# A change to a kernel

A Trainium2 kernel in raw Bass. Each change is traced through the code before it is run; then its result is given, and at the end why.

## The inputs

The reference program's inputs, by name, type and shape:

~~~text
L0_attn_u: float32 [8, 256, 128]
L0_attn_W_in1: float32 [644, 128]
L0_attn_A_log: float32 [4]
L0_attn_conv_w: float32 [384, 384, 4]
L0_attn_conv_b: float32 [384]
L0_attn_prelu_a: float32 []
L0_attn_W_in2: float32 [256, 128]
L0_attn_W_in3: float32 [128, 256]
L0_attn_ln_g: float32 [256]
L0_attn_ln_b: float32 [256]
L0_ffn_wq: float32 [128, 128]
L0_ffn_wk: float32 [128, 128]
L0_ffn_wv: float32 [128, 128]
L0_ffn_wo: float32 [128, 128]
L0_ffn_w_router: float32 [128, 8]
L0_ffn_wg: float32 [8, 128, 384]
L0_ffn_wu: float32 [8, 128, 384]
L0_ffn_wd: float32 [8, 384, 128]
L0_ffn_g1: float32 [128]
L0_ffn_g2: float32 [128]
L0_c: float32 [8, 128]
L0_wmod: float32 [128, 768]
~~~

## The kernel

This version passes the check below. Parts that the changes do not touch are left out, as marked.

~~~python
import concourse.bass as bass
from concourse import mybir
from contextlib import ExitStack
F = mybir.dt.float32
R = mybir.dt.float32r
ALU = mybir.AluOpType
ACT = mybir.ActivationFunctionType
B, L, D = 8, 256, 128
T = L // 128
DI = 2 * D
NS = 64
NH = 4
HP = DI // NH
CH = DI + 2 * NS
CB = CH // 128
KS = 4
AH, AD = 16, 8
NG = 4
NJ = AH // NG
MROW = 3 * AD
E, HID = 8, 384
HB = HID // 128
LN_EPS, RMS_EPS = 1e-5, 1e-6
NEG = -1e30
GA, SBM, CBM, GB = range(4)
DMA = 16
class Signal:
    def __init__(self, sem, per, back=0):
        self.sem, self.per, self.credit = sem, per, per * back
    def at(self, b, n):
        return b * self.per + (self.credit + n)
def apart(eng, parted):
# ... lines 33 to 53 stand in the diff
        CWH = sb("CWH", [128, CB, KS, CH], R)
        CWL = sb("CWL", [128, CB, KS, CH], R)
        in_w = top.enter_context(nc.semaphore("in_w"))
        in_wd = top.enter_context(nc.semaphore("in_wd"))
        P = [top.enter_context(nc.psum_tensor(f"bank{i}", [128, 512], F)) for i in range(8)]
        with ExitStack() as kept:
            def ks(name, shape, dt=F):
                return sb(name, shape, dt, kept)
            HT = ks("HT", [128, B * L])
            U2 = ks("U2", [128, B * T, DI])
# ... lines 64 to 275 stand in the diff
                        last = pe.matmul(P[3][:, m * B:(m + 1) * B], WMOD[:, m * D:(m + 1) * D], SIL[:],
                                         start=True, stop=True)
                    last.then_inc(mod_ps, 1)
                    pe.wait_ge(silb_done, 1)
                    for b in range(B):
                        if b >= 4:
# ... lines 282 to 288 stand in the diff
                        for n in range(4):
                            last = pe.transpose(P[0][:, n * 128:(n + 1) * 128], XN[:, n, :], IDENT)
                        last.then_inc(ht_ps.sem, 1)
                        pe.wait_ge(ht_ev.sem, ht_ev.at(g, 2))
                        pe.wait_ge(dt_ev.sem, dt_ev.at(g - 1, 1))
# ... lines 294 to 296 left out
                        last.then_inc(dt_ps.sem, 1)
                        for n in range(2):
# ... lines 299 to 311 stand in the diff
                def signal(name, per, back=0):
                    return Signal(main.enter_context(nc.semaphore(name)), per, back)
                def start(eng, *signals):
                    for s in signals:
                        eng.sem_inc(s.sem, s.credit)
# ... lines 317 to 383 left out
                PT = ms("PT", [128, NJ, NG, 3 * 128])
# ... lines 385 to 387 left out
                OT = ms("OT", [128, T, D])
# ... lines 389 to 407 left out
                pv_ev = signal("pv_ev", 2, 1)
                ot_ps = signal("ot_ps", 1, 1)
# ... lines 410 to 423 stand in the diff
                            if stage in stages and stage + step in steps:
                                steps[stage + step](r + SHIFT[stage], (odd + SHIFT[stage]) % 2)
                    one(-1, 1, "A")
                    one(0, 0, "AB")
                    with eng.Fori(0, (B - 2) // 2) as i:
                        one(i * 2 + 1, 1, "ABC")
                        one(i * 2 + 2, 0, "ABC")
                    one(B - 1, 1, "BC")
                    one(B, 0, "C")
                QKT, SC, MAXT, PR, PV, OVT, OTT, PROJ = 0, 4, 16, (17, 20, 24, 28), (23, 27, 31), 32, 34, 35
                USES = 36
                def c_bank(n):
                    return P[5 + n % 3]
# ... lines 437 to 461 left out
                def _(pe):
# ... lines 463 to 510 left out
                    def b_seg(b, p):
                        for t in range(T):
# ... lines 513 to 518 stand in the diff
                                      start=True, stop=True).then_inc(seg_ps.sem, 1)
                    def b_st(b, p):
# ... lines 521 to 557 left out
                            last = pe.transpose(P[2][:, t * 128:(t + 1) * 128], HX[p][:, t, :], IDENT)
                        last.then_inc(hxt_ps.sem, 1)
# ... lines 560 to 566 stand in the diff
                        for n in range(4):
# ... lines 568 to 575 left out
                    def c_s(part):
                        def step(b, p):
# ... lines 578 to 580 left out
                            for n in (2 * part, 2 * part + 1):
# ... lines 582 to 585 left out
                                for i, g in enumerate(gs):
                                    rows = slice(32 * j, 32 * j + 32)
# ... lines 588 to 640 left out
                    def c_o(b, p):
# ... lines 642 to 646 left out
                        last.then_inc(ot_ps.sem, 1)
# ... lines 648 to 657 stand in the diff
                                **{f"Cs{i}": c_s(i) for i in range(6)}, "Cm": c_m,
# ... lines 659 to 661 left out
                def _(act):
                    start(act, conv_ev, xt_ev, seg_ev, st_ev, hnt_ev, hxt_ev, qkv_ev, qkt_a, mt_ev, p_ev,
                          ot_ev)
                    def a_x(b, p):
# ... lines 666 to 670 left out
                    def conv(c):
                        def step(b, p):
                            act.wait_ge(conv_ps.sem, conv_ps.at(b, c + 1))
                            act.wait_ge(conv_out.sem, conv_out.at(b - 1, c + 1))
                            nc.scalar.activation(CV[:, c, :], P[(c + 1) % 2][:, 0:L], ACT.Identity,
                                                 bias=CONVB[:, c:c + 1]).then_inc(conv_ev.sem, 1)
                        return step
# ... lines 678 to 745 left out
                    def c_p(j):
                        def step(b, p):
# ... lines 748 to 759 left out
                    def c_pv(u):
                        def step(b, p):
                            act.wait_ge(ov_ps.sem, ov_ps.at(b - 1, 2))
                            last_j = (1, 2, 4)[u]
                            act.wait_ge(pv_ps.sem, pv_ps.at(b, last_j))
                            nc.scalar.activation(OV[:, u:last_j, :].rearrange("p j l -> p (j l)"),
                                                 c_bank(PV[u])[:, 0:(last_j - u) * L], ACT.Copy
                                                 ).then_inc(ov_ev.sem, 1)
                        return step
                    def c_o(b, p):
                        act.wait_ge(ot_ps.sem, ot_ps.at(b, 1))
# ... lines 771 to 777 stand in the diff
                                 **{f"Cpv{u}": c_pv(u) for u in range(3)}, "Co": c_o})
                @block.vector
                def _(dve):
# ... lines 781 to 784 left out
                    nc.vector.memset(XBL[1][:, :, 0:KS - 1].bitcast(F), 0.0).then_inc(zeroed, 1)
                    nc.vector.memset(V9[:, :, :, AD:AD + 1], 1.0)
                    nc.vector.memset(V9[:, :, :, AD + 1:32], 0.0).then_inc(zeroed, 1)
# ... lines 788 to 790 left out
                    nc.vector.memset(PT[:, 0, 0, 0:1], 0.0).then_inc(zeroed, 1)
# ... lines 792 to 795 left out
                    def a_x(b, p):
# ... lines 797 to 801 left out
                    def conv(c):
                        def step(b, p):
                            dve.wait_ge(conv_ev.sem, conv_ev.at(b, c + 1))
                            dve.wait_ge(conv_out.sem, conv_out.at(b, c))
                            nc.vector.tensor_scalar(PM[:], CV[:, c, :], 0.0, PRELU[:, 0:1], ALU.min,
                                                    ALU.mult).then_inc(conv_neg.sem, 1)
                            dve.wait_ge(conv_neg.sem, conv_neg.at(b, c + 1))
                            nc.vector.scalar_tensor_tensor(out=XC[p][:, c, :], in0=CV[:, c, :], scalar=0.0,
                                                           in1=PM[:], op0=ALU.max, op1=ALU.add
                                                           ).then_inc(conv_out.sem, 1)
                        return step
# ... lines 813 to 940 left out
                    def c_ov(b, p):
                        for t in range(T):
# ... lines 943 to 945 left out
                            nc.vector.reciprocal(rec, o[:, :, :, AD]).then_inc(pv_r.sem, 1)
# ... lines 947 to 949 left out
                            nc.vector.tensor_tensor(O[:, t].rearrange("p (g j) d -> p g j d", j=NJ),
                                                    o[:, :, :, 0:AD],
                                                    rec.unsqueeze(3).to_broadcast([128, NG, NJ, AD]),
                                                    ALU.mult).then_inc(pv_ev.sem, 1)
                    def c_o(b, p):
                        dve.wait_ge(wo_ps.sem, wo_ps.at(b, 1))
# ... lines 956 to 962 stand in the diff
                                 "Co": c_o})
# ... lines 964 to 969 stand in the diff
                                G[t][:], TRI.unsqueeze(1).to_broadcast([128, NH, 128]),
                                DA[:, steps_of(b * 2 + t, 1), :].rearrange("p t h -> p (t h)").unsqueeze(2)
                                .to_broadcast([128, NH, 128]), ALU.mult).then_inc(g_done.sem, 1)
                    def b_seg(b, p):
                        pool.wait_ge(cb_ev.sem, cb_ev.at(b, 1))
                        for t in range(T):
                            pool.wait_ge(seg_ev.sem, seg_ev.at(b, t + 1))
                            nc.gpsimd.tensor_tensor(EL[t][:], EL[t][:],
                                                    CBS[:, t, :].unsqueeze(1).to_broadcast([128, NH, 128]),
                                                    ALU.mult).then_inc(m_done.sem, 1)
# ... lines 980 to 986 left out
                    def power(done, ready, n):
                        def step(b, p):
                            pool.wait_ge(ready.sem, ready.at(b, n))
                            nc.gpsimd.tensor_tensor(RSB[:], VEB[:], HALF[:, 0:T], ALU.pow
                                                    ).then_inc(done.sem, 1)
# ... lines 992 to 1000 left out
                        def step(b, p):
                            for at, n in ((0, 2), (L, 3)):
                                pool.wait_ge(p_ev.sem, p_ev.at(b, 3 * j + n))
                                apart(pool, parted)
                                block = PT[:, j, :, at:at + 128]
                                nc.gpsimd.affine_select(out=block, in_=block, compare_op=ALU.is_ge, fill=0.0,
                                                        base=0, pattern=[[0, NG], [1, 128]],
                                                        channel_multiplier=-1).then_inc(p_sel.sem, 1)
# ... lines 1009 to 1029 left out
        with ExitStack() as moe:
# ... lines 1031 to 1080 left out
            def _(sp):
                start(sp, stored)
                with sp.Fori(0, B // 2) as g:
                    sp.wait_ge(res.sem, res.at(g, 3))
                    sp.dma_start(out[:, steps_of(g * 4, 4), :], RES[:]).then_inc(stored.sem, DMA)
                sp.wait_ge(stored.sem, stored.at(B // 2 - 1, DMA))
            @block.gpsimd
            def _(pool):
                for e in range(E):
                    last = nc.gpsimd.memset(RANK[:, e:e + 1], float(E - e))
# ... lines 1091 to 1097 stand in the diff
                    nc.gpsimd.tensor_tensor(WL[1][:, part], RAW[1][:, part], WH[1][:, part].bitcast(F),
                                            ALU.subtract).then_inc(w_lo_up, 1)
# ... lines 1100 to 1102 left out
            def _(act):
                def norm(g):
# ... lines 1105 to 1107 left out
                def turned(g):
                    act.wait_ge(xft_ps.sem, xft_ps.at(g, 1))
                    nc.scalar.activation(XFT[:], P[0][:], ACT.Copy, scale=G2[:, 0:1]).then_inc(xft_ev.sem, 1)
                    act.wait_ge(xft_ev.sem, xft_ev.at(g, 1))
                    nc.scalar.activation(XFH[:], XFT[:], ACT.Copy).then_inc(xf_hi.sem, 1)
# ... lines 1113 to 1137 left out
            def _(dve):
# ... lines 1139 to 1150 left out
                def turned(g):
                    dve.wait_ge(xf_hi.sem, xf_hi.at(g, 1))
                    nc.vector.tensor_tensor(XFL[:], XFT[:], XFH[:].bitcast(F), ALU.subtract
                                            ).then_inc(xf_lo.sem, 1)
# ... lines 1155 to 1234 left out
                for n, part in enumerate(PARTS):
                    dve.wait_ge(w_hi, 2 * n + 1)
                    nc.vector.tensor_tensor(WL[0][:, part], RAW[0][:, part], WH[0][:, part].bitcast(F),
                                            ALU.subtract).then_inc(w_lo_gate, 1)
# ... lines 1239 to 1245 left out
            def _(pe):
                def turned(g):
                    pe.wait_ge(xf_done.sem, xf_done.at(g, 1))
                    for n in range(NQ):
                        last = pe.transpose(P[0][:, n * 128:(n + 1) * 128], XF[:, n, :], IDENT)
                    last.then_inc(xft_ps.sem, 1)
                def logits(g):
# ... lines 1253 to 1259 stand in the diff
                    def down(e):
# ... lines 1261 to 1299 left out
def kernel(**inputs):
# ... lines 1301 to 1304 left out
    def rows(v):
        return np.ascontiguousarray(np.broadcast_to(v.reshape(1, -1), (128, v.size)))
    def cols(v):
        return np.ascontiguousarray(v.reshape(-1, 128).T)
    i = np.arange(128)
    const = np.concatenate([
# ... lines 1311 to 1313 left out
    angle = np.einsum("i,j->ij", np.arange(L, dtype=np.float32), freq)
    angle = np.concatenate([angle, angle], axis=-1)
# ... lines 1316 to 1351 stand in the diff
~~~

## The check

Each version is built for the chip and then run in the instruction-level simulator with its race detector on. The run must end, and the outputs must be finite and agree with the reference within bounds. A version can fail by a data race, a semaphore race, a deadlock, NaN or inf, wrong values, a read of memory that it has not written, or a refusal by the build. The simulator fills memory that was never written with NaN and refuses most reads of bytes that still belong to an earlier tile. The race detector takes semaphore waits and drains, with what follows from them, as order. Queue order serves between TensorE's matmuls and transposes, except in the row-tile case below; on another engine it does not order a compute instruction's write after an earlier compute instruction's read, whatever the distance. It also counts as data races, when nothing orders them, two engines on one PSUM bank and 32-partition quadrant, reads included; two matmuls from different row tiles of one tiling mode into one bank and quadrant; and two Pool instructions in which different Q7 cores both read or both write the same 16 partitions, the cores being counted from each operand's start partition. A wait on an engine's compute instruction covers its earlier compute instructions. Most reads of SBUF or PSUM bytes last written under another tensor's name are refused, padding included.

## Change 1, to the kernel above

~~~diff
--- before.py
+++ after.py
@@ -33,21 +33,36 @@
     eng.sem_inc(parted, 1)
 def steps_of(b, n, size=1):
     return slice(b * size, b * size + n) if isinstance(b, int) else bass.ds(b * size, n)
-def adaln_block(nc, x, cT, wmod, w1T, alog, convw, convb, prelu, w2T, w3T, lng, lnb, wqkv, wo, wr, wg, wu,
-                wd, g1, g2, const, rope, out):
+PACKS = (
+    (("cT", B), ("wmod", 6 * D)),
+    (("const", 640), ("w1T", CH + NH), ("w2T", DI), ("alog", NH), ("convb", CB), ("prelu", 1)),
+    (("lng", 2), ("lnb", 2), ("g1", 1), ("g2", 1), ("wr", E), ("wqkv", 3 * D), ("wo", D), ("w3T", 2 * D),
+     ("rope", 2 * T * AD)),
+)
+def adaln_block(nc, x, packs, convw, wg, wu, wd, out):
     top = ExitStack()
     with top:
         def sb(name, shape, dt=F, ctx=top):
             return ctx.enter_context(nc.sbuf_tensor(name, shape, dt))
         X = sb("X", [128, B * T, D])
         MB = sb("MB", [128, B, 4, D])
-        WR = sb("WR", [128, E])
-        CONST = sb("CONST", [128, 640])
+        def parts(tile, pack):
+            part, at = {}, 0
+            for name, width in pack:
+                part[name] = tile[:, at:at + width]
+                at += width
+            return part
+        PACK = [sb(f"PACK{i}", [128, sum(w for _, w in pack)]) for i, pack in enumerate(PACKS[1:], 1)]
+        part = {**parts(PACK[0], PACKS[1]), **parts(PACK[1], PACKS[2])}
+        CONST, W1, W2, ALOG = (part[n] for n in ("const", "w1T", "w2T", "alog"))
+        CONVB, PRELU, LNG, LNB, G1, G2 = (part[n] for n in ("convb", "prelu", "lng", "lnb", "g1", "g2"))
+        WR, WQKV, WO = (part[n] for n in ("wr", "wqkv", "wo"))
+        W3 = part["w3T"].rearrange("p (c d) -> p c d", c=2)
+        ROPE = part["rope"].rearrange("p (i t d) -> p i t d", i=2, t=T)
         IDENT, UP, TRI = CONST[:, 0:128], CONST[:, 128:256], CONST[:, 256:384]
         MASK = CONST[:, 384:640]
-        HALF = sb("HALF", [128, 4])
+        HALF = sb("HALF", [128, 16])
         H2 = sb("H2", [128, B * T, D])
-        G2 = sb("G2", [128, 1])
         with ExitStack() as after:
             RAW = [sb(f"RAW{i}", [128, E, HID], ctx=after) for i in range(2)]
             WD = sb("WD", [128, E, HB, D], ctx=after)
@@ -64,212 +79,139 @@
             DA = ks("DA", [128, B * T, NH])
             ECS = ks("ECS", [128, B * T, NH])
             EDE = ks("EDE", [128, B * T, NH])
-            W1 = ks("W1", [128, CH + NH])
-            W3 = ks("W3", [128, 2, D])
-            WQKV = ks("WQKV", [128, 3 * D])
-            WO = ks("WO", [128, D])
-            CONVB = ks("CONVB", [128, CB])
-            PRELU = ks("PRELU", [128, 1])
-            LNG = ks("LNG", [128, 2])
-            LNB = ks("LNB", [128, 2])
-            ROPE = ks("ROPE", [128, 2, T, AD])
+            NT = B * T * NH
+            DT = ks("DT", [128, NT])
             with ExitStack() as pre:
                 def ps(name, shape, dt=F):
                     return sb(name, shape, dt, pre)
                 def sem(name):
                     return pre.enter_context(nc.semaphore(name))
                 NGRP = B // 2
-                NT = B * T * NH
-                CT = ps("CT", [128, B])
-                WMOD = ps("WMOD", [128, 6 * D])
+                PACK0 = ps("PACK0", [128, sum(w for _, w in PACKS[0])])
+                part0 = parts(PACK0, PACKS[0])
+                CT, WMOD = part0["cT"], part0["wmod"]
                 SIL = ps("SIL", [128, B])
                 SILB = ps("SILB", [128, B, 128])
                 SA, CA = ps("SA", [128, B]), ps("CA", [128, B])
-                SIGN, MAG = ps("SIGN", [128, B, D]), ps("MAG", [128, B, D])
-                G1 = ps("G1", [128, 1])
-                W2 = ps("W2", [128, DI])
-                ALOG = ps("ALOG", [128, NH])
-                CW = ps("CW", [128, KS, CH])
-                STAT = ps("STAT", [128, 4, 6])
-                MV = ps("MV", [128, 4, 2])
-                VE, RS = ps("VE", [128, 4]), ps("RS", [128, 4])
+                CW = ps("CW", [128, CB, KS, CH])
+                STAT = ps("STAT", [128, B * T, 6])
+                MV = ps("MV", [128, B * T, 2])
+                VE, RS = ps("VE", [128, B * T]), ps("RS", [128, B * T])
                 XN = ps("XN", [128, 4, D])
                 HG = ps("HG", [128, 4, 128])
-                DT, EX, U1, LG, GAP, EQ = (ps(n, [128, NT]) for n in ("DT", "EX", "U1", "LG", "GAP", "EQ"))
-                in_small = sem("in_small")
+                in_pack = sem("in_pack")
+                in_x = [sem(f"in_x{i}") for i in range(2)]
+                in_conv = sem("in_conv")
                 parted = sem("parted")
-                in_x = sem("in_x")
-                in_conv = sem("in_conv")
                 half_set = sem("half_set")
                 silu_done = sem("silu_done")
                 silb_done = sem("silb_done")
                 mod_ps = sem("mod_ps")
                 mod_ev = sem("mod_ev")
-                mod_fix = sem("mod_fix")
+                mod_col = sem("mod_col")
                 conv_hi = sem("conv_hi")
-                conv_lo = sem("conv_lo")
-                norm = Signal(sem("norm"), 3)
-                root = Signal(sem("root"), 1)
+                stats = sem("stats")
+                root = sem("root")
                 xn_done = Signal(sem("xn_done"), 1)
-                ht_ps = Signal(sem("ht_ps"), 1, 1)
+                ht_ps = Signal(sem("ht_ps"), 1)
                 ht_ev = Signal(sem("ht_ev"), 2, 1)
                 ht_copy = Signal(sem("ht_copy"), 1, 1)
                 dt_ps = Signal(sem("dt_ps"), 1)
                 dt_ev = Signal(sem("dt_ev"), 1, 1)
                 u2_ps = Signal(sem("u2_ps"), 2, 1)
                 u2_ev = Signal(sem("u2_ev"), 2, 1)
-                dt_fix = sem("dt_fix")
-                dt_act = sem("dt_act")
-                sums_ps = sem("sums_ps")
                 block = pre.enter_context(nc.Block())
-                small = [(CT, cT), (WMOD, wmod), (CONST, const), (W2, w2T), (W1, w1T), (ALOG, alog),
-                         (CONVB, convb), (PRELU, prelu), (LNG, lng), (LNB, lnb), (WQKV, wqkv), (WO, wo),
-                         (WR, wr), (W3, w3T), (G1, g1), (G2, g2), (ROPE, rope)]
                 @block.sync
                 def _(sp):
-                    for dst, src in small:
-                        sp.dma_start(dst[:], src).then_inc(in_small, DMA)
-                    for c in range(CB):
-                        if c:
-                            sp.wait_ge(conv_hi, c)
-                            sp.wait_ge(conv_lo, c)
-                        sp.dma_start(CW[:], convw[c]).then_inc(in_conv, DMA)
+                    for tile, src in zip([PACK0, *PACK], packs):
+                        sp.dma_start(tile[:], src).then_inc(in_pack, DMA)
+                    sp.dma_start(CW[:, 0], convw[0]).then_inc(in_conv, DMA)
+                    for c in range(1, CB):
+                        sp.dma_start(CW[:, c], convw[c]).then_inc(in_conv, DMA)
                 @block.gpsimd
                 def _(pool):
-                    def conv_rest(c):
-                        pool.wait_ge(conv_hi, c + 1)
-                        nc.gpsimd.tensor_tensor(CWL[:, c], CW[:], CWH[:, c].bitcast(F),
-                                                ALU.subtract).then_inc(conv_lo, 1)
                     nc.gpsimd.memset(HALF[:], -0.5).then_inc(half_set, 1)
                     pool.wait_ge(half_set, 1)
-                    conv_rest(0)
+                    pool.wait_ge(stats, 3)
+                    nc.gpsimd.tensor_tensor(RS[:], VE[:], HALF[:], ALU.pow).then_inc(root, 1)
+                    for c in range(CB):
+                        pool.wait_ge(conv_hi, c + 1)
+                        nc.gpsimd.tensor_tensor(CWL[:, c], CW[:, c], CWH[:, c].bitcast(F), ALU.subtract)
+                    pool.sem_inc(ht_copy.sem, ht_copy.credit)
                     with pool.Fori(0, NGRP) as g:
-                        pool.wait_ge(norm.sem, norm.at(g, 3))
-                        nc.gpsimd.tensor_tensor(RS[:], VE[:], HALF[:], ALU.pow).then_inc(root.sem, 1)
-                    conv_rest(1)
-                    conv_rest(2)
+                        pool.wait_ge(ht_ev.sem, ht_ev.at(g, 2))
+                        apart(pool, parted)
+                        nc.gpsimd.tensor_copy(HT[:, steps_of(g, 512, 512)],
+                                              HG[:].rearrange("p t d -> p (t d)")).then_inc(ht_copy.sem, 1)
                 @block.scalar
                 def _(act):
-                    act.dma_start(X[:, 0:8, :], x[:, 0:8, :]).then_inc(in_x, DMA)
-                    act.dma_start(X[:, 8:16, :], x[:, 8:16, :]).then_inc(in_x, DMA)
-                    act.sem_inc(ht_ev.sem, ht_ev.credit)
+                    for i in range(2):
+                        act.dma_start(X[:, 8 * i:8 * i + 8, :], x[:, 8 * i:8 * i + 8, :]
+                                      ).then_inc(in_x[i], DMA)
                     act.sem_inc(u2_ev.sem, u2_ev.credit)
-                    act.wait_ge(in_small, len(small) * DMA)
-                    nc.scalar.activation(SIL[:], CT[:], ACT.Silu).then_inc(silu_done, 1)
+                    act.wait_ge(in_pack, DMA)
+                    nc.scalar.activation(SIL[:], CT, ACT.Silu).then_inc(silu_done, 1)
                     for b in range(B):
                         act.wait_ge(mod_ps, b + 2)
                         nc.scalar.activation(MB[:, b].rearrange("p m d -> p (m d)"), P[4 + b % 4][:],
                                              ACT.Copy).then_inc(mod_ev, 1)
-                    act.wait_ge(mod_fix, 2)
+                    for c in range(CB):
+                        act.wait_ge(in_conv, DMA * (c + 1))
+                        nc.scalar.activation(CWH[:, c], CW[:, c], ACT.Copy).then_inc(conv_hi, 1)
                     with act.Fori(0, NGRP) as g:
-                        act.wait_ge(ht_ps.sem, ht_ps.at(g, 1))
-                        act.wait_ge(u2_ps.sem, u2_ps.at(g - 1, 2))
-                        act.wait_ge(ht_copy.sem, ht_copy.at(g - 1, 1))
-                        for n in range(2):
-                            nc.scalar.activation(
-                                HG[:, 2 * n:2 * n + 2, :].rearrange("p t d -> p (t d)"),
-                                P[0][:, n * 256:(n + 1) * 256], ACT.Identity,
-                                bias=SA[:, steps_of(g * 2 + n, 1)],
-                                scale=CA[:, steps_of(g * 2 + n, 1)]).then_inc(ht_ev.sem, 1)
                         for n in range(2):
                             act.wait_ge(u2_ps.sem, u2_ps.at(g, n + 1))
                             nc.scalar.activation(U2[:, steps_of(g * 4 + 2 * n, 2), :],
                                                  P[1 + n][:].rearrange("p (t d) -> p t d", t=2),
                                                  ACT.Gelu).then_inc(u2_ev.sem, 1)
-                    nc.scalar.activation(ALOG[:], ALOG[:], ACT.Exp).then_inc(dt_act, 1)
-                    act.wait_ge(dt_fix, 1)
-                    nc.scalar.activation(EX[:], U1[:], ACT.Exp).then_inc(dt_act, 1)
-                    act.wait_ge(dt_fix, 2)
-                    nc.scalar.activation(LG[:], U1[:], ACT.Ln).then_inc(dt_act, 1)
-                    act.wait_ge(sums_ps, 1)
-                    nc.scalar.activation(ECS[:].rearrange("p t h -> p (t h)"), P[4][:, 0:NT], ACT.Exp)
-                    nc.scalar.activation(EDE[:].rearrange("p t h -> p (t h)"), P[4][:, NT:2 * NT], ACT.Exp)
                 @block.vector
                 def _(dve):
-                    def conv_high(c):
-                        dve.wait_ge(in_conv, DMA * (c + 1))
-                        nc.vector.tensor_copy(CWH[:, c], CW[:]).then_inc(conv_hi, 1)
-                    dve.sem_inc(ht_copy.sem, ht_copy.credit)
-                    dve.sem_inc(dt_ev.sem, dt_ev.credit)
+                    def normed(g):
+                        for n in range(4):
+                            at = steps_of(g * 4 + n, 1)
+                            last = nc.vector.tensor_scalar(XN[:, n, :], X[:, at, :], MV[:, at, 0],
+                                                           RS[:, at], ALU.subtract, ALU.mult)
+                        last.then_inc(xn_done.sem, 1)
+                    def turned(g, more):
+                        dve.wait_ge(ht_ps.sem, ht_ps.at(g, 1))
+                        dve.wait_ge(u2_ps.sem, u2_ps.at(g - 1, 2))
+                        dve.wait_ge(ht_copy.sem, ht_copy.at(g - 1, 1))
+                        for n in range(2):
+                            nc.vector.tensor_scalar(
+                                HG[:, 2 * n:2 * n + 2, :].rearrange("p t d -> p (t d)"),
+                                P[0][:, n * 256:(n + 1) * 256], CA[:, steps_of(g * 2 + n, 1)],
+                                SA[:, steps_of(g * 2 + n, 1)], ALU.mult, ALU.add).then_inc(ht_ev.sem, 1)
+                        if more:
+                            normed(g + 1)
+                        dve.wait_ge(dt_ps.sem, dt_ps.at(g, 1))
+                        nc.vector.tensor_copy(DT[:, steps_of(g, 16, 16)], P[3][:, 0:16]
+                                              ).then_inc(dt_ev.sem, 1)
+                    for s in (ht_ev, dt_ev):
+                        dve.sem_inc(s.sem, s.credit)
                     dve.wait_ge(silu_done, 1)
                     nc.vector.tensor_copy(SILB[:], SIL[:].unsqueeze(2).to_broadcast([128, B, 128])
                                           ).then_inc(silb_done, 1)
                     dve.wait_ge(mod_ps, 1)
-                    nc.vector.tensor_copy(SA[:], P[3][:, 0:B]).then_inc(mod_fix, 1)
-                    nc.vector.tensor_scalar(CA[:], P[3][:, B:2 * B], 1.0, None, ALU.add).then_inc(mod_fix, 1)
-                    dve.wait_ge(in_x, 2 * DMA)
-                    conv_high(0)
-                    with dve.Fori(0, NGRP) as g:
-                        for n in range(4):
-                            last = nc.vector.bn_stats(STAT[:, n, :], X[:, steps_of(g * 4 + n, 1), :])
-                        last.then_inc(norm.sem, 1)
-                        dve.wait_ge(norm.sem, norm.at(g, 1))
-                        apart(dve, parted)
-                        for n in range(4):
-                            last = nc.vector.bn_aggr(MV[:, n, :], STAT[:, n, :])
-                        last.then_inc(norm.sem, 1)
-                        dve.wait_ge(norm.sem, norm.at(g, 2))
-                        nc.vector.tensor_scalar(VE[:], MV[:, :, 1], LN_EPS, None, ALU.add
-                                                ).then_inc(norm.sem, 1)
-                        dve.wait_ge(root.sem, root.at(g, 1))
-                        dve.wait_ge(ht_ps.sem, ht_ps.at(g - 1, 1))
-                        for n in range(4):
-                            last = nc.vector.tensor_scalar(XN[:, n, :], X[:, steps_of(g * 4 + n, 1), :],
-                                                           MV[:, n, 0:1], RS[:, n:n + 1], ALU.subtract,
-                                                           ALU.mult)
-                        last.then_inc(xn_done.sem, 1)
-                        dve.wait_ge(ht_ev.sem, ht_ev.at(g, 2))
-                        nc.vector.tensor_copy(HT[:, steps_of(g, 512, 512)],
-                                              HG[:].rearrange("p t d -> p (t d)")).then_inc(ht_copy.sem, 1)
-                        dve.wait_ge(dt_ps.sem, dt_ps.at(g, 1))
-                        nc.vector.tensor_copy(DT[:, steps_of(g, 16, 16)], P[3][:, 0:16]
-                                              ).then_inc(dt_ev.sem, 1)
-                    dve.wait_ge(dt_ev.sem, dt_ev.at(NGRP - 1, 1))
-                    nc.vector.tensor_scalar(U1[:], DT[:], 20.0, None, ALU.min).then_inc(dt_fix, 1)
-                    dve.wait_ge(dt_act, 2)
-                    nc.vector.tensor_scalar(U1[:], EX[:], 1.0, None, ALU.add).then_inc(dt_fix, 1)
-                    dve.wait_ge(dt_fix, 2)
-                    nc.vector.tensor_scalar(GAP[:], U1[:], -1.0, None, ALU.add).then_inc(dt_fix, 1)
-                    dve.wait_ge(dt_fix, 3)
-                    nc.vector.tensor_scalar(EQ[:], GAP[:], 0.0, None, ALU.is_equal)
-                    nc.vector.tensor_scalar(GAP[:], GAP[:], 1e-30, None, ALU.max).then_inc(dt_fix, 1)
-                    dve.wait_ge(dt_fix, 4)
-                    nc.vector.reciprocal(GAP[:], GAP[:])
-                    nc.vector.tensor_tensor(EQ[:], EQ[:], EX[:], ALU.mult).then_inc(dt_fix, 1)
-                    dve.wait_ge(dt_fix, 5)
-                    nc.vector.tensor_tensor(GAP[:], GAP[:], EX[:], ALU.mult).then_inc(dt_fix, 1)
-                    dve.wait_ge(dt_fix, 6)
-                    dve.wait_ge(dt_act, 3)
-                    nc.vector.tensor_tensor(LG[:], LG[:], GAP[:], ALU.mult).then_inc(dt_fix, 1)
-                    dve.wait_ge(dt_fix, 7)
-                    nc.vector.tensor_tensor(LG[:], LG[:], EQ[:], ALU.add).then_inc(dt_fix, 1)
-                    dve.wait_ge(dt_fix, 8)
-                    nc.vector.tensor_tensor(LG[:], LG[:], DT[:], ALU.max).then_inc(dt_fix, 1)
-                    dve.wait_ge(dt_fix, 9)
-                    nc.vector.scalar_tensor_tensor(
-                        out=DA[:], in0=LG[:].rearrange("p (t h) -> p t h", h=NH), scalar=-1.0,
-                        in1=ALOG[:].unsqueeze(1).to_broadcast([128, B * T, NH]), op0=ALU.mult,
-                        op1=ALU.mult).then_inc(dt_fix, 1)
-                    conv_high(1)
-                    conv_high(2)
-                    dve.wait_ge(mod_ev, B)
-                    for i, m in enumerate((GA, GB)):
-                        nc.vector.tensor_scalar(SIGN[:], MB[:, :, m, :], 0.0, 2.0, ALU.is_ge, ALU.mult)
-                        nc.vector.scalar_tensor_tensor(out=MAG[:], in0=MB[:, :, m, :], scalar=-1.0,
-                                                       in1=MB[:, :, m, :], op0=ALU.mult, op1=ALU.max
-                                                       ).then_inc(mod_fix, 1)
-                        dve.wait_ge(mod_fix, 3 + 3 * i)
-                        nc.vector.tensor_scalar(MAG[:], MAG[:], 0.25, None, ALU.max).then_inc(mod_fix, 1)
-                        dve.wait_ge(mod_fix, 4 + 3 * i)
-                        nc.vector.scalar_tensor_tensor(out=MB[:, :, m, :], in0=SIGN[:], scalar=-1.0,
-                                                       in1=MAG[:], op0=ALU.add, op1=ALU.mult
-                                                       ).then_inc(mod_fix, 1)
-                        dve.wait_ge(mod_fix, 5 + 3 * i)
-                    nc.vector.tensor_scalar(MB[:, :, CBM, :], MB[:, :, CBM, :], 1.0, None, ALU.add)
-                    nc.vector.tensor_scalar(WQKV[:], WQKV[:], G1[:, 0:1], None, ALU.mult)
+                    nc.vector.tensor_copy(SA[:], P[3][:, 0:B]).then_inc(mod_col, 1)
+                    nc.vector.tensor_scalar(CA[:], P[3][:, B:2 * B], 1.0, None, ALU.add).then_inc(mod_col, 1)
+                    dve.wait_ge(in_x[0], DMA)
+                    dve.wait_ge(in_x[1], DMA)
+                    for n in range(B * T):
+                        last = nc.vector.bn_stats(STAT[:, n, :], X[:, n, :])
+                    last.then_inc(stats, 1)
+                    dve.wait_ge(stats, 1)
+                    for n in range(B * T):
+                        last = nc.vector.bn_aggr(MV[:, n, :], STAT[:, n, :])
+                    last.then_inc(stats, 1)
+                    dve.wait_ge(stats, 2)
+                    nc.vector.tensor_scalar(VE[:], MV[:, :, 1], LN_EPS, None, ALU.add).then_inc(stats, 1)
+                    dve.wait_ge(root, 1)
+                    normed(0)
+                    with dve.Fori(0, NGRP - 1) as g:
+                        turned(g, True)
+                    turned(NGRP - 1, False)
                 @block.tensor
                 def _(pe):
-                    pe.sem_inc(ht_ps.sem, ht_ps.credit)
                     pe.sem_inc(u2_ps.sem, u2_ps.credit)
                     pe.wait_ge(silu_done, 1)
                     for m in range(2):
@@ -282,7 +224,8 @@
                             pe.wait_ge(mod_ev, b - 3)
                         pe.matmul(P[4 + b % 4][:], SILB[:, b, :], WMOD[:, 2 * D:6 * D], start=True,
                                   stop=True).then_inc(mod_ps, 1)
-                    pe.wait_ge(mod_fix, 2)
+                    pe.wait_ge(mod_col, 2)
+                    pe.wait_ge(in_pack, 2 * DMA)
                     with pe.Fori(0, NGRP) as g:
                         pe.wait_ge(xn_done.sem, xn_done.at(g, 1))
                         pe.wait_ge(ht_ev.sem, ht_ev.at(g - 1, 2))
@@ -299,13 +242,8 @@
                             pe.wait_ge(u2_ev.sem, u2_ev.at(g - 1, n + 1))
                             for t in range(2):
                                 last = pe.matmul(P[1 + n][:, t * DI:(t + 1) * DI], HG[:, 2 * n + t, :],
-                                                 W2[:], start=True, stop=True)
+                                                 W2, start=True, stop=True)
                             last.then_inc(u2_ps.sem, 1)
-                    pe.wait_ge(dt_fix, 10)
-                    pe.wait_ge(mod_ev, B)
-                    dA = DA[:].rearrange("p t h -> p (t h)")
-                    pe.matmul(P[4][:, 0:NT], TRI, dA, start=True, stop=True)
-                    pe.matmul(P[4][:, NT:2 * NT], UP, dA, start=True, stop=True).then_inc(sums_ps, 1)
             with ExitStack() as main:
                 def ms(name, shape, dt=F):
                     return sb(name, shape, dt, main)
@@ -410,14 +348,25 @@
                 ot_ev = signal("ot_ev", 1, 1)
                 wo_ps = signal("wo_ps", 1, 1)
                 h2_done = signal("h2_done", 1, 1)
+                scratch = PT[:].rearrange("p j g l -> p (j g l)")
+                U1, EX, LG, GAP, EQ = (scratch[:, i * NT:(i + 1) * NT] for i in range(5))
+                SIGN, MAG = (scratch[:, 1024 * (1 + i):1024 * (2 + i)].rearrange("p (b d) -> p b d", b=B)
+                             for i in range(2))
+                dt_fix = main.enter_context(nc.semaphore("dt_fix"))
+                dt_act = main.enter_context(nc.semaphore("dt_act"))
+                sums_ps = main.enter_context(nc.semaphore("sums_ps"))
+                sums_ev = main.enter_context(nc.semaphore("sums_ev"))
+                mod_fix = main.enter_context(nc.semaphore("mod_fix"))
                 parted = main.enter_context(nc.semaphore("parted_m"))
                 zeroed = main.enter_context(nc.semaphore("zeroed"))
                 block = main.enter_context(nc.Block())
                 ORDER = [(step[0], step[1:]) for step in (
-                    "Ax Cqkt Bxt Bcb Aconv00 Bseg Cs0 Aconv01 Cs1 Bst By Cs2 Aconv02 Bhv Aout0 Cs3 "
-                    "Aconv10 Cs4 Bhn Cs5 Aconv11 Cm Bw3 Aconv12 Aout1 Cp0 Cp1 Cpv0 Bhxt Cp2 Cpv1 Bqkv "
+                    "Ax Adt Cqkt Bxt Bcb Aconv00 Bseg Cs0 Aconv01 Cs1 Bst By Cs2 Aconv02 Bhv Aout0 Cs3 "
+                    "Aconv10 Cs4 Bhn Cs5 Aconv11 Cm Bw3 Aconv12 Aout1 Asums Amod Cp0 Cp1 Cpv0 Bhxt Cp2 Cpv1 Bqkv "
                     "Cp3 Cpv2 Bv Brope Aconv20 Cov Bsplit Aconv21 Co Aconv22 Ag Aout2").split()]
                 SHIFT = {"A": 1, "B": 0, "C": -1}
+                def only_first(step):
+                    return lambda b, p: step() if isinstance(b, int) and b == 0 else None
                 def rounds(eng, steps):
                     def one(r, odd, stages):
                         for stage, step in ORDER:
@@ -513,6 +462,8 @@
                             pe.wait_ge(g_done.sem, g_done.at(b, t + 1))
                             if t == 0:
                                 pe.wait_ge(qkv_ev.sem, qkv_ev.at(b - 1, 4))
+                                if isinstance(b, int) and b == 0:
+                                    pe.wait_ge(sums_ev, 2)
                             else:
                                 pe.wait_ge(xt_ev.sem, xt_ev.at(b, 1))
                             pe.matmul(P[4 if t == 0 else 2][:], UP, G[t][:].rearrange("p h l -> p (h l)"),
@@ -560,7 +511,7 @@
                     def b_qkv(b, p):
                         pe.wait_ge(hxt_ev.sem, hxt_ev.at(b, 1))
                         for t in range(T):
-                            pe.matmul(P[3 + t][:, 0:3 * D], HXT[:, t, :], WQKV[:], start=True, stop=True
+                            pe.matmul(P[3 + t][:, 0:3 * D], HXT[:, t, :], WQKV, start=True, stop=True
                                       ).then_inc(qkv_ps.sem, 1)
                     def c_qkt(b, p):
                         pe.wait_ge(qk_lo.sem, qk_lo.at(b, 2))
@@ -648,10 +599,16 @@
                         pe.wait_ge(ot_ev.sem, ot_ev.at(b, 1))
                         pe.wait_ge(*freed(b, PROJ))
                         for t in range(T):
-                            last = pe.matmul(c_bank(PROJ)[:, t * D:(t + 1) * D], OT[:, t, :], WO[:],
+                            last = pe.matmul(c_bank(PROJ)[:, t * D:(t + 1) * D], OT[:, t, :], WO,
                                              start=True, stop=True)
                         last.then_inc(wo_ps.sem, 1)
-                    rounds(pe, {"Ax": a_x, **{f"Aconv{c}{ci}": conv(c, ci) for c in range(CB)
+                    def a_sums():
+                        pe.wait_ge(dt_fix, 10)
+                        dA = DA[:].rearrange("p t h -> p (t h)")
+                        pe.matmul(P[4][:, 0:NT], TRI, dA, start=True, stop=True)
+                        pe.matmul(P[4][:, NT:2 * NT], UP, dA, start=True, stop=True).then_inc(sums_ps, 1)
+                    rounds(pe, {"Ax": a_x, "Asums": only_first(a_sums),
+                                **{f"Aconv{c}{ci}": conv(c, ci) for c in range(CB)
                                               for ci in range(CB)},
                                 "Bxt": b_xt, "Bcb": b_cb, "Bseg": b_seg, "Bst": b_st, "By": b_y,
                                 "Bhn": b_hn, "Bw3": b_w3, "Bhxt": b_hxt, "Bqkv": b_qkv, "Cqkt": c_qkt,
@@ -771,7 +728,19 @@
                         act.wait_ge(wo_ps.sem, wo_ps.at(b - 1, 1))
                         nc.scalar.activation(OT[:].rearrange("p t d -> p (t d)"), c_bank(OTT)[:, 0:T * D],
                                              ACT.Copy).then_inc(ot_ev.sem, 1)
-                    rounds(act, {"Ax": a_x, **{f"Aconv{c}2": conv(c) for c in range(CB)},
+                    def a_dt():
+                        nc.scalar.activation(ALOG, ALOG, ACT.Exp).then_inc(dt_act, 1)
+                        act.wait_ge(dt_fix, 1)
+                        nc.scalar.activation(EX, U1, ACT.Exp).then_inc(dt_act, 1)
+                        act.wait_ge(dt_fix, 2)
+                        nc.scalar.activation(LG, U1, ACT.Ln).then_inc(dt_act, 1)
+                    def a_sums():
+                        act.wait_ge(sums_ps, 1)
+                        for i, e in enumerate((ECS, EDE)):
+                            nc.scalar.activation(e[:].rearrange("p t h -> p (t h)"),
+                                                 P[4][:, i * NT:(i + 1) * NT], ACT.Exp).then_inc(sums_ev, 1)
+                    rounds(act, {"Ax": a_x, "Adt": only_first(a_dt), "Asums": only_first(a_sums),
+                                 **{f"Aconv{c}2": conv(c) for c in range(CB)},
                                  "Bxt": b_xt, "Bseg": b_seg, "Bst": b_st, "Bhn": b_hn, "Bhxt": b_hxt,
                                  "Bqkv": b_qkv, "Bv": b_v, "Bsplit": b_split, "Cqkt": c_qkt, "Cm": c_m,
                                  **{f"Cp{j}": c_p(j) for j in range(NJ)},
@@ -956,7 +925,49 @@
                         nc.vector.tensor_tensor(H2[:, steps_of(b * 2, 2), :],
                                                 c_bank(PROJ)[:, 0:T * D].rearrange("p (t d) -> p t d", t=T),
                                                 HX[p][:], ALU.add).then_inc(h2_done.sem, 1)
-                    rounds(dve, {"Ax": a_x, **{f"Aout{c}": conv(c) for c in range(CB)},
+                    def a_dt():
+                        nc.vector.tensor_scalar(U1, DT[:], 20.0, None, ALU.min).then_inc(dt_fix, 1)
+                        dve.wait_ge(dt_act, 2)
+                        nc.vector.tensor_scalar(U1, EX, 1.0, None, ALU.add).then_inc(dt_fix, 1)
+                        dve.wait_ge(dt_fix, 2)
+                        nc.vector.tensor_scalar(GAP, U1, -1.0, None, ALU.add).then_inc(dt_fix, 1)
+                        dve.wait_ge(dt_fix, 3)
+                        nc.vector.tensor_scalar(EQ, GAP, 0.0, None, ALU.is_equal)
+                        nc.vector.tensor_scalar(GAP, GAP, 1e-30, None, ALU.max).then_inc(dt_fix, 1)
+                        dve.wait_ge(dt_fix, 4)
+                        nc.vector.reciprocal(GAP, GAP)
+                        nc.vector.tensor_tensor(EQ, EQ, EX, ALU.mult).then_inc(dt_fix, 1)
+                        dve.wait_ge(dt_fix, 5)
+                        nc.vector.tensor_tensor(GAP, GAP, EX, ALU.mult).then_inc(dt_fix, 1)
+                        dve.wait_ge(dt_fix, 6)
+                        dve.wait_ge(dt_act, 3)
+                        nc.vector.tensor_tensor(LG, LG, GAP, ALU.mult).then_inc(dt_fix, 1)
+                        dve.wait_ge(dt_fix, 7)
+                        nc.vector.tensor_tensor(LG, LG, EQ, ALU.add).then_inc(dt_fix, 1)
+                        dve.wait_ge(dt_fix, 8)
+                        nc.vector.tensor_tensor(LG, LG, DT[:], ALU.max).then_inc(dt_fix, 1)
+                        dve.wait_ge(dt_fix, 9)
+                        nc.vector.scalar_tensor_tensor(
+                            out=DA[:], in0=LG.rearrange("p (t h) -> p t h", h=NH), scalar=-1.0,
+                            in1=ALOG.unsqueeze(1).to_broadcast([128, B * T, NH]), op0=ALU.mult,
+                            op1=ALU.mult).then_inc(dt_fix, 1)
+                        nc.vector.tensor_scalar(WQKV, WQKV, G1, None, ALU.mult).then_inc(mod_fix, 1)
+                    def a_mod():
+                        for i, m in enumerate((GA, GB)):
+                            nc.vector.tensor_scalar(SIGN, MB[:, :, m, :], 0.0, 2.0, ALU.is_ge, ALU.mult)
+                            nc.vector.scalar_tensor_tensor(out=MAG, in0=MB[:, :, m, :], scalar=-1.0,
+                                                           in1=MB[:, :, m, :], op0=ALU.mult, op1=ALU.max
+                                                           ).then_inc(mod_fix, 1)
+                            dve.wait_ge(mod_fix, 2 + 3 * i)
+                            nc.vector.tensor_scalar(MAG, MAG, 0.25, None, ALU.max).then_inc(mod_fix, 1)
+                            dve.wait_ge(mod_fix, 3 + 3 * i)
+                            nc.vector.scalar_tensor_tensor(out=MB[:, :, m, :], in0=SIGN, scalar=-1.0,
+                                                           in1=MAG, op0=ALU.add, op1=ALU.mult
+                                                           ).then_inc(mod_fix, 1)
+                            dve.wait_ge(mod_fix, 4 + 3 * i)
+                        nc.vector.tensor_scalar(MB[:, :, CBM, :], MB[:, :, CBM, :], 1.0, None, ALU.add)
+                    rounds(dve, {"Ax": a_x, "Adt": only_first(a_dt), "Amod": only_first(a_mod),
+                                 **{f"Aout{c}": conv(c) for c in range(CB)},
                                  "Bcb": b_cb, "By": b_y, "Bhv": b_hv, "Bhn": b_hn, "Bw3": b_w3, "Bhxt": b_hxt,
                                  "Brope": b_rope, "Cqkt": c_qkt,
                                  **{f"Cs{i}": c_s(i) for i in range(6)}, "Cm": c_m, "Cov": c_ov,
@@ -964,6 +975,8 @@
                 @block.gpsimd
                 def _(pool):
                     def a_g(b, p):
+                        if isinstance(b, int) and b == 0:
+                            pool.wait_ge(dt_fix, 10)
                         for t in range(T):
                             pool.wait_ge(seg_ps.sem, seg_ps.at(b - 1, t + 1))
                             nc.gpsimd.tensor_tensor(
@@ -1091,7 +1104,7 @@
                 last.then_inc(ranks, 1)
                 def norm(g):
                     pool.wait_ge(ve.sem, ve.at(g, 1))
-                    nc.gpsimd.tensor_tensor(RM4[:], VE4[:], HALF[:], ALU.pow).then_inc(root_m.sem, 1)
+                    nc.gpsimd.tensor_tensor(RM4[:], VE4[:], HALF[:, 0:NQ], ALU.pow).then_inc(root_m.sem, 1)
                 norm(0)
                 for n, part in enumerate(PARTS):
                     pool.wait_ge(w_hi, 2 * n + 2)
@@ -1253,7 +1266,7 @@
                     pe.wait_ge(xft_ev.sem, xft_ev.at(g, 1))
                     pe.wait_ge(route.sem, route.at(g - 1, 18))
                     for n in range(NQ):
-                        last = pe.matmul(P[1][:, n * E:(n + 1) * E], XFT[:, n * 128:(n + 1) * 128], WR[:],
+                        last = pe.matmul(P[1][:, n * E:(n + 1) * E], XFT[:, n * 128:(n + 1) * 128], WR,
                                          start=True, stop=True)
                     last.then_inc(lg_ps.sem, 1)
                 def experts(g, more, split=False):
@@ -1316,36 +1329,41 @@
     sign = np.where(np.arange(AD) < AD // 2, -1.0, 1.0).astype(np.float32)
     rope = np.stack([np.cos(angle), np.sin(angle) * sign]).astype(np.float32)
     w1 = a["L0_attn_W_in1"]
+    small = {
+        "cT": a["L0_c"].T,
+        "wmod": a["L0_wmod"],
+        "const": const,
+        "w1T": w1[DI:].T,
+        "w2T": a["L0_attn_W_in2"].T,
+        "alog": rows(a["L0_attn_A_log"]),
+        "convb": cols(a["L0_attn_conv_b"]),
+        "prelu": rows(a["L0_attn_prelu_a"]),
+        "lng": cols(a["L0_attn_ln_g"]),
+        "lnb": cols(a["L0_attn_ln_b"]),
+        "g1": cols(a["L0_ffn_g1"]),
+        "g2": cols(a["L0_ffn_g2"]),
+        "wr": a["L0_ffn_w_router"],
+        "wqkv": np.concatenate([a["L0_ffn_wq"], a["L0_ffn_wk"], a["L0_ffn_wv"]], axis=1),
+        "wo": a["L0_ffn_wo"],
+        "w3T": a["L0_attn_W_in3"].T.reshape(2, 128, D).transpose(1, 0, 2).reshape(128, 2 * D),
+        "rope": rope.reshape(2, T, 128, AD).transpose(2, 0, 1, 3).reshape(128, 2 * T * AD),
+    }
     data = {
         "x": a["L0_attn_u"].reshape(B * T, 128, D).transpose(1, 0, 2),
-        "cT": a["L0_c"].T,
-        "wmod": a["L0_wmod"],
-        "w1T": w1[DI:].T,
-        "alog": rows(a["L0_attn_A_log"]),
         "convw": a["L0_attn_conv_w"].transpose(1, 2, 0).reshape(CB, 128, KS, CH),
-        "convb": cols(a["L0_attn_conv_b"]),
-        "prelu": rows(a["L0_attn_prelu_a"]),
-        "w2T": a["L0_attn_W_in2"].T,
-        "w3T": a["L0_attn_W_in3"].T.reshape(2, 128, D).transpose(1, 0, 2),
-        "lng": cols(a["L0_attn_ln_g"]),
-        "lnb": cols(a["L0_attn_ln_b"]),
-        "wqkv": np.concatenate([a["L0_ffn_wq"], a["L0_ffn_wk"], a["L0_ffn_wv"]], axis=1),
-        "wo": a["L0_ffn_wo"],
-        "wr": a["L0_ffn_w_router"],
         "wg": a["L0_ffn_wg"].transpose(1, 0, 2),
         "wu": a["L0_ffn_wu"].transpose(1, 0, 2),
         "wd": a["L0_ffn_wd"].reshape(E, HB, 128, D).transpose(2, 0, 1, 3),
-        "g1": cols(a["L0_ffn_g1"]),
-        "g2": cols(a["L0_ffn_g2"]),
-        "const": const,
-        "rope": rope.reshape(2, T, 128, AD).transpose(2, 0, 1, 3),
     }
+    for i, pack in enumerate(PACKS):
+        data[f"pack{i}"] = np.concatenate([small[name] for name, _ in pack], axis=1)
     data = {k: np.ascontiguousarray(v) for k, v in data.items()}
     nc = bacc.Bacc("TRN2", target_bir_lowering=False, num_devices=1)
     args = {k: nc.dram_tensor(f"in_{k}", v.shape, mybir.dt.float32, kind="ExternalInput").ap()
             for k, v in data.items()}
     out = nc.dram_tensor("out_0", (128, B * T, D), mybir.dt.float32, kind="ExternalOutput").ap()
-    adaln_block(nc, **args, out=out)
+    adaln_block(nc, args["x"], [args[f"pack{i}"] for i in range(len(PACKS))], args["convw"], args["wg"],
+                args["wu"], args["wd"], out)
     r = run(nc, [{f"in_{k}": v for k, v in data.items()}], core_ids=[0])
     got = r.results[0]["out_0"]
     return np.ascontiguousarray(got.transpose(1, 0, 2)).reshape(B, L, D)
~~~

### Trace

1. Hunks in order.
- Signature and `PACKS`: seventeen small inputs become three packs; `PACK1`, `PACK2` are top-level tiles, names become slices; `HALF` grows to 16 columns.
- `kept`: weight tiles removed, `DT` moved in.
- `pre` allocations: `PACK0`; `CW` now `[128, CB, KS, CH]`; `STAT`, `MV`, `VE`, `RS` cover 16 tiles; new semaphores `in_pack`, `in_x[0..1]`, `mod_col`, `stats`; `root` is no longer a `Signal`; `conv_lo` removed; `ht_ps` loses its credit.
- Sync: three pack DMAs on `in_pack`, three `CW` DMAs on `in_conv`, no waits between them.
- Pool: one `pow`, three `CWL` subtracts, the `HT` copy loop.
- ScalarE: waits `in_pack` at 16; takes the `CWH` copies; loses the `HG` affine and the dt and sums work.
- VectorE: batched statistics, `normed`, `turned`, reading `P[0]`, `P[3]`.
- TensorE: waits `mod_col` 2 and `in_pack` 32; sums matmuls removed.
- `main`: scratch slices of `PT`; steps `Adt`, `Asums`, `Amod` through `only_first`; `P[4]`, `dt_fix`, `dt_act`, `sums_ps`, `sums_ev`, `mod_fix`.
- `b_seg`, `a_g`: first-batch waits. `WQKV`, `WO`, `WR`, `W2` lose `[:]`. MoE `HALF[:, 0:NQ]`. Host packing.

2. `in_pack`, increments. The sync engine issues
`for tile, src in zip([PACK0, *PACK], packs): sp.dma_start(tile[:], src).then_inc(in_pack, DMA)`.
Three DMAs go out back to back, each adding 16, so the value runs from 0 to 48. No wait separates them. The removed code also shared one semaphore, but it waited for the whole total, `len(small) * DMA` = 17 × 16 = 272, which only all DMAs together can meet.

3. `in_pack`, first wait. ScalarE runs `act.wait_ge(in_pack, DMA)` and then `activation(SIL[:], CT, ACT.Silu)`, where `CT` is columns 0 to 7 of `PACK0`. Does the value 16 mean that `PACK0` has landed? The Trainium skill, "DMA: Bandwidth & Descriptors", states that a DMA's 16 is made of one increment per participating engine. It adds that completion is not first-in-first-out per issuing engine, and that with two DMAs in flight on one semaphore the later one's early completions can fill the count. Each pack spans 128 partitions and so uses 16 engines. Ten increments from `PACK0` and six from `PACK1` reach 16, or the 16 of a later pack taken as a whole. Before this wait ScalarE issues only two `X` DMAs and `sem_inc(u2_ev...)`, and none of these orders the packs. The wait can be met by different increments: a semaphore race, present in the program's structure on every schedule, at the first wait ScalarE executes.

4. Consequence for data. The read of `CT`, and the reads of `WMOD` by TensorE after `pe.wait_ge(silu_done, 1)`, hang on that same wait. They are left without a sure order after the `PACK0` write, and both come after the faulty wait.

5. `pe.wait_ge(in_pack, 2 * DMA)`. It guards `IDENT` and `W2` in `PACK1`. The value 32 of 48 can be made by `PACK0` with `PACK2`, so the same ambiguity recurs. No printed line waits for 48. `PACK2` is first used in `main` according to the printed lines; whether the end of the block orders that DMA is not shown.

6. `in_conv`. Before, `sp.wait_ge(conv_hi, c)` and `sp.wait_ge(conv_lo, c)` kept one DMA in flight, so 16(c+1) was exact. Now three are in flight and ScalarE waits `DMA * (c + 1)` = 16, 32, 48. The waits for c = 0 and c = 1 are ambiguous, and only c = 2 is exact. These follow the eight `MB` copies in ScalarE's stream, later than step 3.

7. `in_x`. One DMA per semaphore, and VectorE waits `in_x[0]` and `in_x[1]` at 16 each before `bn_stats`. Both are exact.

8. Statistics chain. `stats` reaches 1 after 16 `bn_stats`, 2 after 16 `bn_aggr`, and 3 after `VE`, with self waits at 1 and 2. Pool waits 3, writes `RS` `[128,16]` from `VE` and `HALF`, both `[128,16]`, and raises `root`. `dve.wait_ge(root, 1)` precedes `normed(0)` and covers `MV` through `stats`.

9. Loop counts, NGRP = 4. `ht_ev.at(g, n)` = 2g + 2 + n. For g = 0, TensorE waits `xn_done` 1 and `ht_ev.at(-1, 2)` = 2, met by VectorE's credit. It transposes into `P[0]` and raises `ht_ps` to 1, with `ht_ps.at(0,1)` = 1 without credit. VectorE waits `u2_ps.at(-1,2)` = 2 (credit) and `ht_copy.at(-1,1)` = 1, which Pool gives only after three `CWL` subtracts. Those need `conv_hi`, which needs `mod_ps` up to 9; TensorE supplies that before its loop, so no cycle forms. For g = 3, `ht_ev.at(3,2)` = 10 = 2 + 8. `normed` is called for 0 to 3, and the write of `XN` for g + 1 follows `ht_ps.at(g,1)`, which covers the transposes that read it.

10. Same-engine reads of `SA`, `CA` in `turned`. They are written by VectorE with `mod_col`; TensorE waits `mod_col` 2 before raising `ht_ps`, which VectorE waits on. The order follows. That wait also keeps the dt matmul into `P[3]` after those reads of `P[3]`.

11. Pool neighbours. The three subtracts read different `CW[:, c]` and write different `CWL[:, c]`, all from partition 0, so each core keeps its own 16 partitions. `HG` is rewritten only after `ht_copy.at(g - 1, 1)`.

12. `main`. NT = 64. The five dt slices take columns 0 to 319 of `PT`, `SIGN` 1024 to 2047 and `MAG` 2048 to 3071, inside 4 × 4 × 384 = 6144. The first call `one(-1, 1, "A")` gives b = 0, and no later integer call gives A with b = 0. `memset(PT[:, 0, 0, 0:1], 0.0)` writes column 0, which `U1` then overwrites; the waits near it are in left-out lines. `mod_fix` now gains one increment from the `WQKV` scaling in `a_dt`, so for i = 0 the three increments give 2, 3, 4, matching the waits; for i = 1 they give 5, 6, 7. `dt_fix` totals 10 as before. Whether TensorE's `b_qkv` is ordered after the `WQKV` scaling depends on unseen waits. All of this runs after the `pre` block.

13. Space. `CW` grows from 6 KiB to 18 KiB, while `SIGN` and `MAG` (4 KiB each) leave `pre`. The packs hold the same bytes as the tiles they replace. Allocations are left out, so the total cannot be formed.

14. Weighing. The earliest fault is `act.wait_ge(in_pack, DMA)` against three unordered DMAs on one semaphore. It is certain from the printed lines and comes before the read of `CT` that it fails to guard. The waits `in_pack` 32 and `in_conv` 16 and 32 repeat it later. A data race report on `PACK0` or `CW` is the second candidate, and a refusal for space is only possible. The forecast is a semaphore race on `in_pack`.

Verdict before the run: it fails with a semaphore race (chance of passing: 4 in 100).

### Result

The version failed with a semaphore race.

~~~text
SemaphoreRace: Activation (I-97) waits for semaphore $102 in_pack >= 16, which can be met by SP (I-52) (incremented it to 16) and also by SP (I-54) (incremented it to 48): on hardware the wait may pass after either.
~~~

## Trying a fix

Step 3 found it: Activation's `in_pack >= 16` can be met by SP I-52 or I-54. Steps 5 and 6 name the same slip at 32 and on `in_conv`. Give each of these DMAs its own semaphore; `PACK2` also needs a wait in `pre`, since none of its own exists.

~~~diff
--- before.py
+++ after.py
@@ -100,7 +100,7 @@
                 XN = ps("XN", [128, 4, D])
                 HG = ps("HG", [128, 4, 128])
-                in_pack = sem("in_pack")
+                in_pack = [sem(f"in_pack{i}") for i in range(len(PACKS))]
                 in_x = [sem(f"in_x{i}") for i in range(2)]
-                in_conv = sem("in_conv")
+                in_conv = [sem(f"in_conv{c}") for c in range(CB)]
                 parted = sem("parted")
                 half_set = sem("half_set")
@@ -124,9 +124,8 @@
                 @block.sync
                 def _(sp):
-                    for tile, src in zip([PACK0, *PACK], packs):
-                        sp.dma_start(tile[:], src).then_inc(in_pack, DMA)
-                    sp.dma_start(CW[:, 0], convw[0]).then_inc(in_conv, DMA)
-                    for c in range(1, CB):
-                        sp.dma_start(CW[:, c], convw[c]).then_inc(in_conv, DMA)
+                    for tile, src, landed in zip([PACK0, *PACK], packs, in_pack):
+                        sp.dma_start(tile[:], src).then_inc(landed, DMA)
+                    for c in range(CB):
+                        sp.dma_start(CW[:, c], convw[c]).then_inc(in_conv[c], DMA)
                 @block.gpsimd
                 def _(pool):
@@ -150,5 +149,5 @@
                                       ).then_inc(in_x[i], DMA)
                     act.sem_inc(u2_ev.sem, u2_ev.credit)
-                    act.wait_ge(in_pack, DMA)
+                    act.wait_ge(in_pack[0], DMA)
                     nc.scalar.activation(SIL[:], CT, ACT.Silu).then_inc(silu_done, 1)
                     for b in range(B):
@@ -157,6 +156,7 @@
                                              ACT.Copy).then_inc(mod_ev, 1)
                     for c in range(CB):
-                        act.wait_ge(in_conv, DMA * (c + 1))
+                        act.wait_ge(in_conv[c], DMA)
                         nc.scalar.activation(CWH[:, c], CW[:, c], ACT.Copy).then_inc(conv_hi, 1)
+                    act.wait_ge(in_pack[2], DMA)
                     with act.Fori(0, NGRP) as g:
                         for n in range(2):
@@ -226,5 +226,5 @@
                                   stop=True).then_inc(mod_ps, 1)
                     pe.wait_ge(mod_col, 2)
-                    pe.wait_ge(in_pack, 2 * DMA)
+                    pe.wait_ge(in_pack[1], DMA)
                     with pe.Fori(0, NGRP) as g:
                         pe.wait_ge(xn_done.sem, xn_done.at(g, 1))
~~~

Each of the six loads now has a semaphore with one producer, so 16 means that its own tile has landed, and no load is held back. Four more semaphores are taken in `pre`, which should fit. ScalarE waits for `PACK2` before the block ends, as it once waited for all small inputs. The main risk is a second fault in `main`: the scratch in `PT`, `P[4]` or `MB` rests on left-out waits that the first failure kept from being tested. Chance of passing: 70 in 100.

The patched version passed the check.

The run confirms the patch, though not on a chip. It cures the fault: all six loads stay in flight, each with its own count. ScalarE's `act.wait_ge(in_pack[2], DMA)` stands before its Gelu loop, which reads nothing of `PACK2`, so it stands earlier than it need; the end of that stream would also serve. No run tested the `in_conv` edits or that wait alone, so the try's statement that `PACK2` needs a wait in `pre` is not shown: the end of the block may order that load. The forecast's risk in `main` was a guess at left-out lines, and no fault showed there.

## Why change 1 failed

The message shows that two different DMAs can meet the wait for 16. The rule behind it rests on the Trainium skill, "DMA: Bandwidth & Descriptors": a count shared by DMAs in flight proves that one of them has landed only when it is their full total. The original kernel shared `in_small` safely because it waited for 17 × 16 = 272.

On a chip the data read can be stale: that page reports stale partitions observed on trn2, in one test program, when two in-flight DMAs shared one semaphore.

The trace in hindsight. Step 3 decided it, and it holds. The patched version also removes the faults of steps 5 and 6 and adds a wait on `PACK2`, whose order step 5 left open.

Steps 12 and 13 rested on left-out lines and said so. The space doubt of step 13 was already settled by the first run, which was built and reached the simulator. The pass settles, for the checker only, the doubts of step 12 about the `PT` memset against `U1` and the `WQKV` scaling against `b_qkv`.

To carry over. When a change puts several DMAs in flight on one semaphore, check that every wait on it asks for the full total of those that can be in flight at that wait. A DMA ordered after the wait, or after the DMAs that the wait counts have landed, does no harm. To wait for one DMA while others are in flight, give it a semaphore of its own. Check this also where waits that kept one DMA in flight are removed.
